# Layer-1 LayerNorm and quantisation tail on the Vector engine: `amax` reductions, `dq`/`dq_out` hand-over and the `to_int_ready` signal reordered

A Trainium2 kernel in raw Bass, reviewed for correctness before it was run.

## The reference

~~~python
import numpy as np
import jax
import jax.numpy as jnp
def _softmax(x, axis=-1):
    return jax.nn.softmax(x, axis=axis)
def _gelu(x):
    return jax.nn.gelu(x, approximate=True)
def _silu(x):
    return jax.nn.silu(x)
def _sigmoid(x):
    return jax.nn.sigmoid(x)
def _layernorm(x, axis=-1, eps=1e-05):
    m = jnp.mean(x, axis=axis, keepdims=True)
    v = jnp.var(x, axis=axis, keepdims=True)
    return (x - m) / jnp.sqrt(v + eps)
def _scatter_add(tgt, idx, src, axis=0):
    return tgt.at[idx].add(src)
def _segment_sum(src, seg, n):
    return jax.ops.segment_sum(src, seg, n)
kernel_name = 'mk_adaln_ffn_d2_seqx_r8_5ba528'
def setup_inputs(seed: int=0):
    np.random.seed(seed)
    _w = jnp.asarray
    def _rec_inputs():
        import jax
        import jax.numpy as jnp
        _rk = jax.random.key(seed)
        x = -0.000125 + 0.9999 * jax.random.normal(jax.random.fold_in(_rk, 1), (32, 128, 128), jnp.float32)
        _lenS = 128 - jax.random.randint(jax.random.fold_in(_rk, 7), (32,), 0, max(1, 128 // 4) + 1, jnp.int32)
        _lenS2 = 128 - jax.random.randint(jax.random.fold_in(_rk, 8), (32,), 0, max(1, 128 // 4) + 1, jnp.int32)
        cond_1024 = -0.00493535 + 1.00056 * jax.random.normal(jax.random.fold_in(_rk, 11), (32, 128), jnp.float32)
        return (x, cond_1024)
    x, cond_1024 = _rec_inputs()
    def _L0_cond_setup():
        import jax, jax.numpy as jnp
        import numpy as np
        INPUT_DIM = 128
        HIDDEN_DIM = 128
        CHUNK_SIZE = 4
        def _linear_params(key, fan_in, fan_out):
            kw, kb = jax.random.split(key)
            bound = 1.0 / np.sqrt(fan_in)
            W = jax.random.uniform(kw, (fan_in, fan_out), jnp.float32, -bound, bound)
            b = jax.random.uniform(kb, (fan_out,), jnp.float32, -bound, bound)
            return (W, b)
        def _gru_forward(x, h0, Wz, bz, Wr, br, Wh, bh, Wp, bp):
            B, T, D = x.shape
            t = jnp.arange(T)
            do_prop = ((t + 1) % CHUNK_SIZE == 0) & (t < T - 1)
            xs = jnp.transpose(x, (1, 0, 2))
            def step(h, inp):
                x_t, prop = inp
                comb = jnp.concatenate([x_t, h], axis=-1)
                z = jax.nn.sigmoid(comb @ Wz + bz)
                r = jax.nn.sigmoid(comb @ Wr + br)
                comb2 = jnp.concatenate([x_t, r * h], axis=-1)
                h_cand = jnp.tanh(comb2 @ Wh + bh)
                h_new = (1.0 - z) * h + z * h_cand
                h_next = jnp.where(prop, jnp.tanh(h_new @ Wp + bp), h_new)
                return (h_next, h_new)
            _, ys = jax.lax.scan(step, h0, (xs, do_prop))
            return jnp.transpose(ys, (1, 0, 2))
        key = jax.random.key(seed)
        ks = jax.random.split(key, 6)
        x = jax.random.normal(ks[0], (64, 64, INPUT_DIM), jnp.float32)
        h0 = jax.random.normal(ks[1], (64, HIDDEN_DIM), jnp.float32)
        Wz, bz = _linear_params(ks[2], INPUT_DIM + HIDDEN_DIM, HIDDEN_DIM)
        Wr, br = _linear_params(ks[3], INPUT_DIM + HIDDEN_DIM, HIDDEN_DIM)
        Wh, bh = _linear_params(ks[4], INPUT_DIM + HIDDEN_DIM, HIDDEN_DIM)
        Wp, bp = _linear_params(ks[5], HIDDEN_DIM, HIDDEN_DIM)
        return {'x': x, 'h0': h0, 'Wz': Wz, 'bz': bz, 'Wr': Wr, 'br': br, 'Wh': Wh, 'bh': bh, 'Wp': Wp, 'bp': bp}
    _L0_cond_all = _L0_cond_setup()
    _L0_cond_in = {k: v for k, v in _L0_cond_all.items() if k in ('Wz', 'bz', 'Wr', 'br', 'Wh', 'bh', 'Wp', 'bp')}
    del _L0_cond_all
    def _L0_ffn_setup():
        import jax, jax.numpy as jnp
        import numpy as np
        D = 128
        E = 12
        HS = 2 * D
        HR = 3 * D
        TAU = 1.5
        def _geglu(h):
            a, g = jnp.split(h, 2, axis=-1)
            return a * jax.nn.gelu(g, approximate=False)
        key = jax.random.key(seed)
        ks = jax.random.split(key, 12)
        def xavier(k, shape):
            fan_in, fan_out = (shape[-2], shape[-1])
            lim = jnp.sqrt(6.0 / (fan_in + fan_out))
            return jax.random.uniform(k, shape, jnp.float32, -lim, lim)
        x = jax.random.normal(ks[0], (2, 128, D), jnp.float32)
        Ws1 = xavier(ks[1], (D, 2 * HS))
        bs1 = jnp.zeros((2 * HS,), jnp.float32)
        Ws2 = xavier(ks[2], (HS, D))
        bs2 = jnp.zeros((D,), jnp.float32)
        We1 = xavier(ks[3], (E, D, 2 * HR))
        be1 = jnp.zeros((E, 2 * HR), jnp.float32)
        We2 = xavier(ks[4], (E, HR, D))
        be2 = jnp.zeros((E, D), jnp.float32)
        Wr = xavier(ks[5], (D, E))
        br = jnp.zeros((E,), jnp.float32)
        return {'x': x, 'Ws1': Ws1, 'bs1': bs1, 'Ws2': Ws2, 'bs2': bs2, 'We1': We1, 'be1': be1, 'We2': We2, 'be2': be2, 'Wr': Wr, 'br': br}
    _L0_ffn_all = _L0_ffn_setup()
    _L0_ffn_in = {k: v for k, v in _L0_ffn_all.items() if k in ('Ws1', 'bs1', 'Ws2', 'bs2', 'We1', 'be1', 'We2', 'be2', 'Wr', 'br')}
    del _L0_ffn_all
    def _L1_cond_setup():
        import jax, jax.numpy as jnp
        import numpy as np
        import math
        N, T, D, H = (64, 64, 128, 128)
        key = jax.random.key(seed)
        k1, k2, k3, k4 = jax.random.split(key, 4)
        x = jax.random.normal(k1, (N, T, D), dtype=jnp.float32)
        h0 = jax.random.normal(k2, (N, H), dtype=jnp.float32)
        Wx = jax.random.normal(k3, (D, H), dtype=jnp.float32) / math.sqrt(D)
        Wh = jax.random.normal(k4, (H, H), dtype=jnp.float32) / math.sqrt(H)
        b = jnp.zeros((H,), dtype=jnp.float32)
        return {'x': x, 'h0': h0, 'Wx': Wx, 'Wh': Wh, 'b': b}
    _L1_cond_all = _L1_cond_setup()
    _L1_cond_in = {k: v for k, v in _L1_cond_all.items() if k in ('Wx', 'Wh', 'b')}
    del _L1_cond_all
    def _L1_ffn_setup():
        import jax, jax.numpy as jnp
        import numpy as np
        EPS = 1e-05
        def layernorm(x, w, b):
            mu = jnp.mean(x, axis=-1, keepdims=True)
            var = jnp.mean(jnp.square(x - mu), axis=-1, keepdims=True)
            return (x - mu) * jax.lax.rsqrt(var + EPS) * w + b
        def act_quant_fake(x):
            scale = 127.0 / jnp.clip(jnp.max(jnp.abs(x), axis=-1, keepdims=True), EPS, None)
            return jnp.clip(jnp.round(x * scale), -128.0, 127.0) / scale
        def weight_quant_fake(w):
            scale = 1.0 / jnp.clip(jnp.mean(jnp.abs(w)), EPS, None)
            return jnp.clip(jnp.round(w * scale), -1.0, 1.0) / scale
        def bitlinear(x, w, b):
            dqx = x + jax.lax.stop_gradient(act_quant_fake(x) - x)
            dqw = w + jax.lax.stop_gradient(weight_quant_fake(w) - w)
            return jnp.einsum('btd,hd->bth', dqx, dqw) + b
        key = jax.random.key(seed)
        ks = jax.random.split(key, 5)
        dim, hidden = (128, 512)
        B, T = (8, 256)
        return {'x': jax.random.normal(ks[0], (B, T, dim), dtype=jnp.float32), 'ln1_w': jnp.ones((dim,), jnp.float32), 'ln1_b': jnp.zeros((dim,), jnp.float32), 'w1': jax.random.normal(ks[1], (hidden, dim), jnp.float32) * (1.0 / np.sqrt(dim)), 'b1': jax.random.normal(ks[2], (hidden,), jnp.float32) * 0.01, 'ln2_w': jnp.ones((hidden,), jnp.float32), 'ln2_b': jnp.zeros((hidden,), jnp.float32), 'w2': jax.random.normal(ks[3], (dim, hidden), jnp.float32) * (1.0 / np.sqrt(hidden)), 'b2': jax.random.normal(ks[4], (dim,), jnp.float32) * 0.01}
    _L1_ffn_all = _L1_ffn_setup()
    _L1_ffn_in = {k: v for k, v in _L1_ffn_all.items() if k in ('ln1_w', 'ln1_b', 'w1', 'b1', 'ln2_w', 'ln2_b', 'w2', 'b2')}
    del _L1_ffn_all
    return {'x': x, 'cond_1024': cond_1024, 'L0_cond_Wz': _L0_cond_in['Wz'], 'L0_cond_bz': _L0_cond_in['bz'], 'L0_cond_Wr': _L0_cond_in['Wr'], 'L0_cond_br': _L0_cond_in['br'], 'L0_cond_Wh': _L0_cond_in['Wh'], 'L0_cond_bh': _L0_cond_in['bh'], 'L0_cond_Wp': _L0_cond_in['Wp'], 'L0_cond_bp': _L0_cond_in['bp'], 'L0_ffn_Ws1': _L0_ffn_in['Ws1'], 'L0_ffn_bs1': _L0_ffn_in['bs1'], 'L0_ffn_Ws2': _L0_ffn_in['Ws2'], 'L0_ffn_bs2': _L0_ffn_in['bs2'], 'L0_ffn_We1': _L0_ffn_in['We1'], 'L0_ffn_be1': _L0_ffn_in['be1'], 'L0_ffn_We2': _L0_ffn_in['We2'], 'L0_ffn_be2': _L0_ffn_in['be2'], 'L0_ffn_Wr': _L0_ffn_in['Wr'], 'L0_ffn_br': _L0_ffn_in['br'], 'L1_cond_Wx': _L1_cond_in['Wx'], 'L1_cond_Wh': _L1_cond_in['Wh'], 'L1_cond_b': _L1_cond_in['b'], 'L1_ffn_ln1_w': _L1_ffn_in['ln1_w'], 'L1_ffn_ln1_b': _L1_ffn_in['ln1_b'], 'L1_ffn_w1': _L1_ffn_in['w1'], 'L1_ffn_b1': _L1_ffn_in['b1'], 'L1_ffn_ln2_w': _L1_ffn_in['ln2_w'], 'L1_ffn_ln2_b': _L1_ffn_in['ln2_b'], 'L1_ffn_w2': _L1_ffn_in['w2'], 'L1_ffn_b2': _L1_ffn_in['b2']}
def reference(x, cond_1024, L0_cond_Wz, L0_cond_bz, L0_cond_Wr, L0_cond_br, L0_cond_Wh, L0_cond_bh, L0_cond_Wp, L0_cond_bp, L0_ffn_Ws1, L0_ffn_bs1, L0_ffn_Ws2, L0_ffn_bs2, L0_ffn_We1, L0_ffn_be1, L0_ffn_We2, L0_ffn_be2, L0_ffn_Wr, L0_ffn_br, L1_cond_Wx, L1_cond_Wh, L1_cond_b, L1_ffn_ln1_w, L1_ffn_ln1_b, L1_ffn_w1, L1_ffn_b1, L1_ffn_ln2_w, L1_ffn_ln2_b, L1_ffn_w2, L1_ffn_b2):
    import jax
    import jax.numpy as jnp
    def _L0_cond_ref(x, h0, Wz, bz, Wr, br, Wh, bh, Wp, bp):
        import jax, jax.numpy as jnp
        import numpy as np
        INPUT_DIM = 128
        HIDDEN_DIM = 128
        CHUNK_SIZE = 4
        def _linear_params(key, fan_in, fan_out):
            kw, kb = jax.random.split(key)
            bound = 1.0 / np.sqrt(fan_in)
            W = jax.random.uniform(kw, (fan_in, fan_out), jnp.float32, -bound, bound)
            b = jax.random.uniform(kb, (fan_out,), jnp.float32, -bound, bound)
            return (W, b)
        def _gru_forward(x, h0, Wz, bz, Wr, br, Wh, bh, Wp, bp):
            B, T, D = x.shape
            t = jnp.arange(T)
            do_prop = ((t + 1) % CHUNK_SIZE == 0) & (t < T - 1)
            xs = jnp.transpose(x, (1, 0, 2))
            def step(h, inp):
                x_t, prop = inp
                comb = jnp.concatenate([x_t, h], axis=-1)
                z = jax.nn.sigmoid(comb @ Wz + bz)
                r = jax.nn.sigmoid(comb @ Wr + br)
                comb2 = jnp.concatenate([x_t, r * h], axis=-1)
                h_cand = jnp.tanh(comb2 @ Wh + bh)
                h_new = (1.0 - z) * h + z * h_cand
                h_next = jnp.where(prop, jnp.tanh(h_new @ Wp + bp), h_new)
                return (h_next, h_new)
            _, ys = jax.lax.scan(step, h0, (xs, do_prop))
            return jnp.transpose(ys, (1, 0, 2))
        return _gru_forward(x, h0, Wz, bz, Wr, br, Wh, bh, Wp, bp)
    def _L0_ffn_ref(x, Ws1, bs1, Ws2, bs2, We1, be1, We2, be2, Wr, br):
        import jax, jax.numpy as jnp
        import numpy as np
        D = 128
        E = 12
        HS = 2 * D
        HR = 3 * D
        TAU = 1.5
        def _geglu(h):
            a, g = jnp.split(h, 2, axis=-1)
            return a * jax.nn.gelu(g, approximate=False)
        B, T, Dm = x.shape
        xf = x.reshape(-1, Dm)
        ys = _geglu(xf @ Ws1 + bs1) @ Ws2 + bs2
        logits = (xf @ Wr + br) / TAU
        top_val, top_idx = jax.lax.top_k(logits, 2)
        top_w = jax.nn.softmax(top_val, axis=-1)
        onehot = jax.nn.one_hot(top_idx, E, dtype=x.dtype)
        w = jnp.einsum('nke,nk->ne', onehot, top_w)
        h = jnp.einsum('nd,edh->enh', xf, We1) + be1[:, None, :]
        act = _geglu(h)
        yE = jnp.einsum('enh,ehd->end', act, We2) + be2[:, None, :]
        yr = jnp.einsum('end,ne->nd', yE, w)
        return (ys + yr).reshape(B, T, Dm)
    def _L1_cond_ref(x, h0, Wx, Wh, b):
        import jax, jax.numpy as jnp
        import numpy as np
        import math
        N, T, D, H = (64, 64, 128, 128)
        xW = jnp.einsum('ntd,dh->nth', x, Wx) + b
        def step(prev_h, xw_t):
            next_h = jnp.tanh(prev_h @ Wh + xw_t)
            return (next_h, next_h)
        _, hs = jax.lax.scan(step, h0, jnp.swapaxes(xW, 0, 1))
        return jnp.swapaxes(hs, 0, 1)
    def _L1_ffn_ref(x, ln1_w, ln1_b, w1, b1, ln2_w, ln2_b, w2, b2):
        import jax, jax.numpy as jnp
        import numpy as np
        EPS = 1e-05
        def layernorm(x, w, b):
            mu = jnp.mean(x, axis=-1, keepdims=True)
            var = jnp.mean(jnp.square(x - mu), axis=-1, keepdims=True)
            return (x - mu) * jax.lax.rsqrt(var + EPS) * w + b
        def act_quant_fake(x):
            scale = 127.0 / jnp.clip(jnp.max(jnp.abs(x), axis=-1, keepdims=True), EPS, None)
            return jnp.clip(jnp.round(x * scale), -128.0, 127.0) / scale
        def weight_quant_fake(w):
            scale = 1.0 / jnp.clip(jnp.mean(jnp.abs(w)), EPS, None)
            return jnp.clip(jnp.round(w * scale), -1.0, 1.0) / scale
        def bitlinear(x, w, b):
            dqx = x + jax.lax.stop_gradient(act_quant_fake(x) - x)
            dqw = w + jax.lax.stop_gradient(weight_quant_fake(w) - w)
            return jnp.einsum('btd,hd->bth', dqx, dqw) + b
        h = layernorm(x, ln1_w, ln1_b)
        h = bitlinear(h, w1, b1)
        h = jax.nn.gelu(h, approximate=False)
        h = layernorm(h, ln2_w, ln2_b)
        out = bitlinear(h, w2, b2)
        return out
    x = x + _L0_ffn_ref(_L0_cond_ref(x, cond_1024, L0_cond_Wz, L0_cond_bz, L0_cond_Wr, L0_cond_br, L0_cond_Wh, L0_cond_bh, L0_cond_Wp, L0_cond_bp), L0_ffn_Ws1, L0_ffn_bs1, L0_ffn_Ws2, L0_ffn_bs2, L0_ffn_We1, L0_ffn_be1, L0_ffn_We2, L0_ffn_be2, L0_ffn_Wr, L0_ffn_br)
    x = x + _L1_ffn_ref(_L1_cond_ref(x, cond_1024, L1_cond_Wx, L1_cond_Wh, L1_cond_b), L1_ffn_ln1_w, L1_ffn_ln1_b, L1_ffn_w1, L1_ffn_b1, L1_ffn_ln2_w, L1_ffn_ln2_b, L1_ffn_w2, L1_ffn_b2)
    return x
_drawn_inputs = setup_inputs
def setup_inputs(seed=0):
    import zlib
    import numpy as np
    out = dict(_drawn_inputs(seed))
    spreads = {'L0_ffn_bs1': (0.0, 0.491),
     'L0_ffn_bs2': (0.0, 0.1),
     'L0_ffn_be1': (0.0, 0.62),
     'L0_ffn_be2': (0.0, 0.1),
     'L0_ffn_br': (0.0, 0.1),
     'L1_cond_b': (0.0, 0.331),
     'L1_ffn_ln1_w': (1.0, 0.2),
     'L1_ffn_ln1_b': (0.0, 0.1),
     'L1_ffn_ln2_w': (1.0, 0.2),
     'L1_ffn_ln2_b': (0.0, 0.1)}
    factors = {'L0_cond_bz': 5.453,
     'L0_cond_Wr': 5.211,
     'L0_cond_br': 8.0,
     'L0_cond_bp': 2.767,
     'L0_ffn_Ws1': 2.921,
     'L0_ffn_Ws2': 2.821,
     'L0_ffn_We1': 4.434,
     'L0_ffn_We2': 4.135,
     'L1_ffn_b1': 4.78,
     'L1_ffn_b2': 6.817}
    for name, (base, spread) in spreads.items():
        noise = np.random.default_rng([zlib.crc32(name.encode()), seed]).standard_normal(out[name].shape)
        drawn = base * np.exp(spread * noise) if base else spread * noise
        out[name] = jnp.asarray(drawn.astype(out[name].dtype))
    for name, factor in factors.items():
        out[name] = (out[name] * factor).astype(out[name].dtype)
    return out
~~~

## The kernel before

This version passed the check below.

Parts that the change does not touch are left out, as marked.

~~~python
from contextlib import ExitStack
import concourse.bass as bass
from concourse import mybir
F32 = mybir.dt.float32
BF16 = mybir.dt.bfloat16
F16 = mybir.dt.float16
I32 = mybir.dt.int32
U32 = mybir.dt.uint32
ALU = mybir.AluOpType
ACT = mybir.ActivationFunctionType
AX_X = mybir.AxisListType.X
P = 128
BATCH, STEPS, D = 32, 128, 128
TOKENS = BATCH * STEPS
QUAD = 4
QUADS = STEPS // QUAD
PAIRS = QUADS // 2
E = 12
HS, HR = 2 * D, 3 * D
TAU = 1.5
HID = 512
EPS = 1e-5
MAGIC = 12582912.0
N_SLOT_TILES = 2 * TOKENS // P + E
N_SLOT_TILES += -N_SLOT_TILES % 4
REGION = TOKENS + P
N_ROWS = E * REGION + P
# ... lines 28 to 30 left out
BR_AT = BS2_AT + D
BG_AT = BR_AT + P
N_BIAS = BG_AT + 3 * P
BIAS_ROWS = N_BIAS // P
W_SCALE = 64.0
ds = bass.ds
def valid(q, lo=0, hi=QUADS):
    return lo <= q < hi if isinstance(q, int) else True
def build(nc, x_t, x_tok, h0_t, gru_w, gru_wp, gru_bp, we1, we2, ws1, ws2, wr, bias,
          rnn_wx, rnn_wh, rnn_b, w1_t, w2_t, ln1_w, ln1_b, b1, ln2_w, ln2_b, b2, out):
    with ExitStack() as ctx:
        def sb(name, shape, dt=F32):
            return ctx.enter_context(nc.sbuf_tensor(name, shape, dt))
        def sem(name):
            return ctx.enter_context(nc.semaphore(name))
        bank = [ctx.enter_context(nc.psum_tensor(f"bank{i}", [P, 512], F32)) for i in range(8)]
        slots_in = nc.dram_tensor("slots_in", (N_ROWS, D), F32, kind="Internal").ap()
        slots_out = nc.dram_tensor("slots_out", (N_SLOT_TILES * P, D), F32, kind="Internal").ap()
# ... lines 49 to 84 left out
        ln1w_sb = sb("ln1w_sb", [P, D])
        ln1b_sb = sb("ln1b_sb", [P, D])
        b1_sb = sb("b1_sb", [P, HID])
        ln2w_sb = sb("ln2w_sb", [P, HID])
# ... lines 89 to 156 left out
        late = [xt_sb[:, i * 2 * HID:(i + 1) * 2 * HID].rearrange("q (a n) -> q a n", a=2) for i in range(4)]
        hid, gel, n2, ln2 = late
        wq_tmp = gel
        y_got = we1_sb[:, 0:2 * QUADS * D].rearrange("q (k j n) -> q k j n", k=2, j=QUADS)
# ... lines 161 to 171 left out
        better = sb("better", [P, 4])
        rsq = sb("rsq", [P, 4])
        rsq_t = sb("rsq_t", [P, 5, 4])
        amax = sb("amax", [P, 4])
        amax_e = sb("amax_e", [P, 4])
        inv = sb("inv", [P, 4])
        to_int = sb("to_int", [P, 4])
        step4 = sb("step4", [P, 4])
        dq = sb("dq", [P, 4])
        dq_out = sb("dq_out", [P, 2])
        n1 = sb("n1", [P, 2, D])
        ln1 = sb("ln1", [P, 2, D])
        qm1 = sb("qm1", [P, 2, D])
        q1 = sb("q1", [P, 2, D], BF16)
# ... lines 186 to 276 left out
        m1_done = sem("m1_done")
        m1_scaled = sem("m1_scaled")
        hid_ready = sem("hid_ready")
        gel_ready = sem("gel_ready")
# ... lines 281 to 285 left out
        to_int_ready = sem("to_int_ready")
        dq_ready = sem("dq_ready")
        o_ready = sem("o_ready")
        o_out = [sem(f"o_out{p}") for p in range(2)]
# ... lines 290 to 293 left out
        ROUTER_STEPS = 3
        W_CHUNKS = 2 * E
        PICK_STEPS = 6
# ... lines 297 to 319 left out
        def _(sp):
# ... lines 321 to 338 left out
            for dst, src in ((wx_sb, rnn_wx), (rwh_sb, rnn_wh), (rb_sb, rnn_b), (w1_raw, w1_t), (w2_raw, w2_t)):
                sp.dma_start(dst[:, :], src).then_inc(l1_in, 16)
            for dst, src in ((ln1w_sb, ln1_w), (ln1b_sb, ln1_b), (b1_sb, b1), (ln2w_sb, ln2_w),
                             (ln2b_sb, ln2_b), (b2_sb, b2)):
                sp.dma_start(dst[:, :], src.to_broadcast([P, src.shape[1]])).then_inc(l1_in, 16)
# ... lines 344 to 385 left out
        def _(pool):
# ... lines 387 to 402 left out
            pool.iota(iota_e[:, :], [[1, E]], base=0, channel_multiplier=0,
                      allow_small_or_imprecise_dtypes=True).then_inc(consts, 1)
            pool.iota(iota_t[:, :], [[1, N_SLOT_TILES]], base=0, channel_multiplier=0,
                      allow_small_or_imprecise_dtypes=True).then_inc(consts, 1)
            pool.iota(region_at[:, :], [[REGION, E]], base=0, channel_multiplier=0,
                      allow_small_or_imprecise_dtypes=True).then_inc(consts, 1)
            pool.memset(acc[:, :], 0.0).then_inc(acc_ready, 1)
            pool.wait_ge(ffn_in, 16 * 3)
# ... lines 411 to 477 left out
            for m in range(-1, PAIRS + 2):
# ... lines 479 to 484 left out
                if 0 <= m - 2 < PAIRS:
                    for p in range(2):
                        pool.wait_ge(m1_scaled, 2 * (m - 2) + p + 1)
                        pool.tensor_tensor(hid[:, p, :], hid[:, p, :], b1_sb[:, :], ALU.add).then_inc(hid_ready, 1)
                if m + 3 < PAIRS:
# ... lines 490 to 496 left out
        def _(pe):
# ... lines 498 to 507 left out
            def x_product(q, p, g):
                pe.matmul(gate_input(p, g), gx[:, g, :], xt_sb[:, ds(q * P, P)],
                          start=(g != 2), stop=False, skip_group_check=True)
            def x_bias(p, g):
                pe.matmul(gate_input(p, g), bias3[:, BG_AT + g * P:BG_AT + (g + 1) * P], scale_row[:, :],
                          start=False, stop=False, skip_group_check=True)
            def x_part(q, p, g):
                x_product(q, p, g)
                x_bias(p, g)
            def add(dst, w, v):
                return pe.matmul(dst, w, v, start=False, stop=False, skip_group_check=True)
            def add_high(dst, w, g, v):
                add(dst, w[:, 0, g, :], v[:, 0, :])
                add(dst, w[:, 1, g, :], v[:, 0, :])
            def shared_up(p, part):
                at = slice(part * HS // 2, (part + 1) * HS // 2)
                return pe.matmul(a_ps[:, at], h2[p][:, :, :], ws1_sb[:, at], start=(part == 0), stop=False,
                                 skip_group_check=True)
            def turn_h(p):
                pe.transpose(t_ps[:, 0:P], h2[p][:, :, :], ident[:, :]).then_inc(hT_done, 1)
            def logits(p):
                pe.matmul(l_ps[:, 0:E], h2[p][:, :, :], wr_sb[:, :], start=True, stop=False)
                pe.matmul(l_ps[:, 0:E], ones_b[0:3, :], bias3[:, BR_AT:BR_AT + E], start=False,
                          stop=True).then_inc(lg_done, 1)
            def shared_bias(half):
                add(a_ps[:, half * HS:(half + 1) * HS], ones_b[0:3, :],
# ... lines 534 to 619 left out
            def ranks(j):
                pe.wait_ge(any_ready, j + 1)
                at = y_ps[:, rank_at:rank_at + E]
                pe.matmul(at, before[:, :], any_q[:, :], start=True, stop=False, skip_group_check=True)
                return pe.matmul(at, ones_b[:, :], acc[:, :], start=False, stop=True, skip_group_check=True)
            def down_bias():
                pe.matmul(y_ps[:, 0:D], ones_b[0:3, :], bias3[:, BS2_AT:BS2_AT + D], start=True, stop=False,
                          skip_group_check=True)
            def shared_down(j):
                pe.wait_ge(s_at_ready, j + 1)
# ... lines 630 to 639 left out
            gru_quad(QUADS // 2 - 1, 0)
            gru_quad(QUADS // 2 - 1, 1, last=True)
            o = 1
            pe.wait_ge(h_ready, 4 * QUADS)
# ... lines 644 to 654 left out
            pe.wait_ge(wsum_ready, 2)
            pe.matmul(l_ps[:, wsum_at:wsum_at + 2], ones_f[:, :], w_abs[:, :], start=True, stop=True)\
              .then_inc(wsum_done, 1)
            pe.wait_ge(rank_ready, QUADS - 1)
            ranks(QUADS - 1).then_inc(rank_done, 1)
            pe.matmul(l_ps[:, count_at:count_at + E], ones_b[:, :], any_q[:, :], start=True, stop=False)
            pe.matmul(l_ps[:, count_at:count_at + E], ones_b[:, :], acc[:, :], start=False,
                      stop=True).then_inc(count_done, 1)
            shared_turn(QUADS - 1)
            pe.wait_ge(rank_ready, QUADS)
# ... lines 665 to 677 left out
            def expert(i, p, n):
# ... lines 679 to 691 left out
                if valid(i, 0, N_SLOT_TILES):
                    e = expert_of(n, p)
                    for half, ps in enumerate((eg_ps, ea_ps)):
# ... lines 695 to 699 left out
                        mm = pe.matmul(ps[p][:, 0:HR], scale_row[:, :], bias3[:, ds(e * (2 * HR) + (B1_AT + at), HR)],
                                       start=False, stop=True)
                        mm.then_inc(up_done, 1)
                if valid(i - 2, 0, N_SLOT_TILES):
# ... lines 704 to 708 left out
                    pe.matmul(ey_ps[p][:, 0:D], ones_b[0:3, :], bias3[:, ds(e * D + B2_AT, D)], start=False,
                              stop=True).then_inc(ey_done, 1)
            def four_experts(i):
                expert(i, 0, 0)
# ... lines 713 to 734 left out
            def rnn_x(p):
                pe.matmul(rx_ps[p][:, 0:P], wx_sb[:, :], x1_t[:, p, :], start=True, stop=False, skip_group_check=True)
            def turn_r(p):
                pe.transpose(rt_ps[:, p * P:(p + 1) * P], r_t[p][:, :, :], ident[:, :]).then_inc(rT_done, 1)
# ... lines 739 to 744 left out
            def up(i):
                pe.matmul(m1_ps[i][:, :], q1_t[:, i, :], w1_q[:, :], start=True, stop=True).then_inc(m1_done, 1)
            def down(i):
                for c in range(4):
                    mm = pe.matmul(m2_ps[:, i * P:(i + 1) * P], q2_t[:, i, c * P:(c + 1) * P],
                                   w2_q[:, c * P:(c + 1) * P], start=(c == 0), stop=(c == 3), skip_group_check=True)
                mm.then_inc(m2_done, 1)
            def layer1(m):
                for p in range(2):
                    for s in range(QUAD):
                        t = 8 * m + 4 * p + s
                        if valid(m, 0, PAIRS):
# ... lines 757 to 764 left out
                            pe.matmul(rx_ps[p][:, s * BATCH:(s + 1) * BATCH], rwh_sb[:, :], prev, start=False,
                                      stop=False, skip_group_check=True).then_inc(r_done, 1)
                        at = (p, s)
                        if at == (0, 0) and valid(m - 1, 0, PAIRS):
# ... lines 769 to 811 left out
        def _(act):
# ... lines 813 to 848 left out
            gru_quad(QUADS // 2 - 1, 0)
            gru_quad(QUADS // 2 - 1, 1, last=True)
            keep_h(QUADS - 1)
            shared_gelu(QUADS - 1)
# ... lines 853 to 892 left out
            def round1(m, p):
                act.wait_ge(to_int_ready, m + 1)
                if p == 0 and valid(m - 1, 0, PAIRS):
                    act.wait_ge(q1_ready, m)
                act.activation(qm1[:, p, :], ln1[:, p, :], ACT.Copy, bias=MAGIC,
                               scale=to_int[:, p:p + 1]).then_inc(qm1_ready, 1)
            def round2(m, p):
                act.wait_ge(to_int_ready, m + 3)
                act.activation(ln2[:, p, :], ln2[:, p, :], ACT.Copy, bias=MAGIC,
                               scale=to_int[:, 2 + p:3 + p]).then_inc(qm2_ready, 1)
            def integers2(m, p):
                act.wait_ge(qm2_ready, 2 * m + 1 + p)
                if p == 0 and valid(m - 1, 0, PAIRS):
                    act.wait_ge(q2T_done, 2 * m)
                act.activation(q2[:, p, :], ln2[:, p, :], ACT.Copy, bias=-MAGIC).then_inc(q2_ready, 1)
            def scale_m1(m, p):
                act.wait_ge(m1_done, 2 * m + p + 1)
                if p == 0:
                    act.wait_ge(dq_ready, m + 1)
                act.activation(hid[:, p, :], m1_ps[p][:, :], ACT.Copy, scale=dq[:, p:p + 1]).then_inc(m1_scaled, 1)
            def gelu(m, p):
                act.wait_ge(hid_ready, 2 * m + p + 1)
# ... lines 915 to 960 left out
        def _(dve):
# ... lines 962 to 971 left out
            dve.memset(mv[:, :, :], 1.0).then_inc(mv_init, 1)
            dve.memset(amax[:, :], 1.0).then_inc(mv_init, 1)
            dve.memset(dq[:, :], 0.0).then_inc(mv_init, 1)
            dve.wait_ge(gru_in, 16 * 4)
            for w, part, c in ((g_w[:, 1, :, :], slice(0, 3), 0.5), (wp_sb[:, :].unsqueeze(1), slice(3, 4), 0.5)):
# ... lines 977 to 1034 left out
            def router(j, p, part):
                n = ROUTER_STEPS * j
                if part == 0:
# ... lines 1038 to 1040 left out
                    dve.tensor_copy(touched[:, 0:1], lg[p][:, 0:1])
                    dve.max(top[p][:, :], lg[p][:, :]).then_inc(rt, 1)
                else:
                    dve.wait_ge(rt, n + 1)
# ... lines 1045 to 1073 left out
            for n, w in enumerate((w1_raw, w2_raw)):
                dve.tensor_reduce(w_abs[:, n:n + 1], w[:, :], AX_X, ALU.add, apply_absolute_value=True)\
                   .then_inc(wsum_ready, 1)
            shared_act(QUADS - 1)
# ... lines 1078 to 1087 left out
            dve.wait_ge(sl, 3)
            dve.tensor_scalar(cnt[:, 2, :], cnt[:, 1, :], MAGIC, None, ALU.subtract).then_inc(sl, 1)
            dve.wait_ge(sl, 4)
            dve.tensor_tensor_scan(ends[:, :], ones_e[:, :], cnt[:, 2, :], 0.0, ALU.mult, ALU.add).then_inc(sl, 1)
            dve.tensor_scalar(spare[:, :], cnt[0:1, 2, :], -float(P), float(REGION), ALU.mult, ALU.add).then_inc(sl, 1)
            dve.wait_ge(sl, 6)
            dve.tensor_tensor(past[:, :, :], ends[0:1, :].unsqueeze(1).to_broadcast([1, N_SLOT_TILES, E]),
                              iota_t[:, :].unsqueeze(2).to_broadcast([1, N_SLOT_TILES, E]), ALU.is_le).then_inc(sl, 1)
            dve.wait_ge(sl, 7)
            dve.tensor_tensor(past_spare[:, :, :], past[:, :, :],
                              spare[:, :].unsqueeze(1).to_broadcast([1, N_SLOT_TILES, E]), ALU.mult).then_inc(sl, 1)
            dve.wait_ge(sl, 8)
            dve.tensor_reduce(start_s[:, :], past_spare[:, :, :], AX_X, ALU.add).then_inc(sl, 1)
            dve.wait_ge(sl, 9)
            dve.scalar_tensor_tensor(start_f[:, :], iota_t[:, :], float(P), start_s[:, :], ALU.mult, ALU.add)\
               .then_inc(sl, 1)
            dve.wait_ge(sl, 10)
            dve.tensor_scalar(start_m[:, :], start_f[:, :], float(E * REGION), None, ALU.min).then_inc(sl, 1)
            dve.wait_ge(sl, 11)
            dve.tensor_copy(start_row[:, :], start_m[:, :]).then_inc(start_ready, 1)
            dve.tensor_reduce(eid_f[:, :], past[:, :, :], AX_X, ALU.add).then_inc(sl, 1)
            dve.wait_ge(sl, 12)
            dve.tensor_scalar(eid_m[:, :], eid_f[:, :], float(E - 1), None, ALU.min).then_inc(sl, 1)
            dve.wait_ge(sl, 13)
            dve.tensor_copy(eid[:, :], eid_m[:, :]).then_inc(eid_ready, 1)
            add_shared(QUADS - 1)
            dve.tensor_tensor(cnt[:, 3, :], ends[:, :], cnt[:, 2, :], ALU.subtract).then_inc(sl, 1)
            dve.wait_ge(sl, 14)
            dve.scalar_tensor_tensor(shift[:, :], cnt[:, 3, :], float(P), region_at[:, :], ALU.mult,
                                     ALU.subtract).then_inc(sl, 1)
            dve.wait_ge(rt, ROUTER_STEPS * QUADS)
            for k in range(2):
                dve.tensor_tensor(hot[:, k, :, :], iota_e[:, :].unsqueeze(1).to_broadcast([P, QUADS, E]),
                                  top_i[:, :, k:k + 1].to_broadcast([P, QUADS, E]), ALU.is_equal).then_inc(sl, 1)
            dve.wait_ge(sl, 17)
            for k in range(2):
                dve.tensor_tensor(picked[:, k, :, :], hot[:, k, :, :],
                                  shift[:, :].unsqueeze(1).to_broadcast([P, QUADS, E]), ALU.mult).then_inc(sl, 1)
            dve.tensor_tensor(v_gap[:, :], top_v[:, :, 0], top_v[:, :, 1], ALU.subtract).then_inc(gap_ready, 1)
            dve.wait_ge(wsum_done, 1)
            dve.tensor_scalar(w_mean[:, :], l_ps[:, wsum_at:wsum_at + 2], 1.0 / (D * HID), EPS, ALU.mult, ALU.max).then_inc(wq, 1)
            dve.wait_ge(wq, 1)
            dve.reciprocal(w_inv[:, :], w_mean[:, :]).then_inc(wq, 1)
            for n in range(2):
                dve.tensor_scalar(step4[:, 2 * n:2 * n + 2], w_mean[:, n:n + 1].to_broadcast([P, 2]), 1.0 / 127.0, None,
                                  ALU.mult).then_inc(wq, 1)
            def slot_rows():
                dve.wait_ge(sl, 19)
                dve.tensor_reduce(shift_f[:, :, :], picked[:, :, :, :], AX_X, ALU.add).then_inc(sl, 1)
                dve.wait_ge(sl, 20)
                dve.wait_ge(picks, PICK_STEPS * QUADS)
                dve.tensor_tensor(slot_f[:, :, :], shift_f[:, :, :], sent_f[:, :, :], ALU.add).then_inc(sl, 1)
                dve.wait_ge(sl, 21)
                dve.tensor_copy(slot[:, :, :], slot_f[:, :, :]).then_inc(slot_ready, 1)
                dve.wait_ge(th_ready, 1)
                dve.tensor_scalar(pick_w[:, 0, :], th[:, :], 0.5, 0.5, ALU.mult, ALU.add).then_inc(pw_ready, 1)
                dve.tensor_scalar(pick_w[:, 1, :], th[:, :], -0.5, 0.5, ALU.mult, ALU.add).then_inc(pw_ready, 1)
            def ternary(n):
                w, wq_out = ((w1_raw, w1_q), (w2_raw, w2_q))[n]
                dve.wait_ge(wq, 4 + 2 * n)
                dve.tensor_scalar(wq_tmp[:, 0, :], w[:, :], w_inv[:, n:n + 1], MAGIC, ALU.mult, ALU.add).then_inc(wq, 1)
                dve.wait_ge(wq, 5 + 2 * n)
                dve.tensor_scalar(wq_tmp[:, 1, :], wq_tmp[:, 0, :], MAGIC + 1.0, MAGIC - 1.0, ALU.min, ALU.max)\
                   .then_inc(wq, 1)
                dve.wait_ge(wq, 6 + 2 * n)
                dve.tensor_scalar(wq_out[:, :], wq_tmp[:, 1, :], MAGIC, None, ALU.subtract).then_inc(wq_ready, 1)
            def low_part(i, p):
                dve.wait_ge(xg_hi_ready, i + 1)
                dve.tensor_tensor(xg_t[p][:, 1, :], ex_ps[:, 0:P], xg_t[p][:, 0, :], ALU.subtract)\
                   .then_inc(xg_t_ready, 1)
            def expert(k, p):
                i = 2 * k + p
                if valid(i + 1, 0, N_SLOT_TILES):
                    low_part(i + 1, 1 - p)
                if valid(i, 0, N_SLOT_TILES):
                    dve.wait_ge(e_gelu, i + 1)
                    dve.wait_ge(up_done, 2 * i + 2)
                    if valid(i - 2, 0, N_SLOT_TILES):
                        dve.wait_ge(eT_done, i - 1)
                    dve.scalar_tensor_tensor(e_act[p][:, :], ea_ps[p][:, 0:HR], 1.0 / W_SCALE, e_gl[p][:, :], ALU.mult,
                                             ALU.mult).then_inc(e_act_ready, 1)
                if valid(i - 2, 0, N_SLOT_TILES):
                    dve.wait_ge(ey_done, i - 1)
                    if valid(i - 4, 0, N_SLOT_TILES):
                        dve.wait_ge(e_y_out[p], 16 * (k - 1))
                    dve.tensor_copy(e_y[p][:, :], ey_ps[p][:, 0:D]).then_inc(e_y_ready, 1)
            low_part(0, 0)
            expert(0, 0)
            slot_rows()
            expert(0, 1)
            ternary(0)
            expert(1, 0)
            ternary(1)
            expert(1, 1)
            with dve.Fori(2, N_SLOT_TILES // 2 - 1) as k:
                expert(k, 0)
                expert(k, 1)
            for i in range(N_SLOT_TILES - 2, N_SLOT_TILES + 2):
                expert(i // 2, i % 2)
            dve.wait_ge(pw_ready, 2)
            dve.wait_ge(mv_init, 3)
            dve.wait_ge(res_ready, QUADS)
            def row(j):
                return res[:, ds(j, 1), :].rearrange("q a n -> q (a n)")
            def layer1(m, at):
                has_c, has_1, has_3, has_5 = (valid(m + i, 0, PAIRS) for i in (1, -1, -3, -5))
                done = [0]
                def sig(ins):
                    ins.then_inc(dv, 1)
                    done[0] += 1
                    return done[0]
                def after(n):
                    dve.wait_ge(dv, at + n)
                def summed(p):
                    if has_c:
                        if p == 0:
                            dve.wait_ge(gathered, 64 * (m + 2))
                        dve.scalar_tensor_tensor(y_sum[:, p, :], y_got[:, 0, ds(2 * (m + 1) + p, 1), :].rearrange("q a n -> q (a n)"), pick_w[:, 0, ds(2 * (m + 1) + p, 1)],
                                                 row(2 * (m + 1) + p), ALU.mult, ALU.add)
                def combined(p):
                    if has_c:
                        if p == 0 and valid(m, 0, PAIRS):
                            dve.wait_ge(x1T_done, m + 1)
                            dve.wait_ge(x1_kept, m + 1)
                        dve.scalar_tensor_tensor(x1[:, p, :], y_got[:, 1, ds(2 * (m + 1) + p, 1), :].rearrange("q a n -> q (a n)"), pick_w[:, 1, ds(2 * (m + 1) + p, 1)],
                                                 y_sum[:, p, :], ALU.mult, ALU.add).then_inc(x1_ready, 1)
                def centred1(p):
                    if has_1:
                        ins = dve.scalar_tensor_tensor(n1[:, p, :], rt_ps[:, p * P:(p + 1) * P], mv[:, p, 0:1],
                                                       ln1w_sb[:, :], ALU.subtract, ALU.mult)
                        if p == 1:
                            ins.then_inc(n1_read, 1)
                def centred2(p):
                    if has_3:
                        ins = dve.scalar_tensor_tensor(n2[:, p, :], gel[:, p, :], mv[:, 2 + p, 0:1], ln2w_sb[:, :],
                                                       ALU.subtract, ALU.mult)
                        if p == 1:
                            ins.then_inc(n2_read, 1)
                def may_give_results():
                    if has_5:
                        dve.wait_ge(m2_done, 2 * m - 8)
                        if valid(m - 6, 0, PAIRS):
                            for p in range(2):
                                dve.wait_ge(o_out[p], 16 * (m - 5))
                def result(p):
                    if has_5:
                        dve.scalar_tensor_tensor(o_sb[p][:, :], m2_ps[:, p * P:(p + 1) * P],
                                                 dq_out[:, p:p + 1], row(2 * (m - 5) + p), ALU.mult,
                                                 ALU.add).then_inc(o_ready, 1)
                n = 0
                if has_1:
                    dve.wait_ge(rT_done, 2 * m)
                    for p in range(2):
                        n = sig(dve.bn_stats(stats[:, p, :], rt_ps[:, p * P:(p + 1) * P]))
                if has_3:
                    dve.wait_ge(gel_ready, 2 * m - 4)
                    for p in range(2):
                        n = sig(dve.bn_stats(stats[:, 2 + p, :], gel[:, p, :]))
                if has_1 or has_3:
                    summed(0)
                    after(n)
                    sig(dve.tensor_copy(touched[:, 1:2], stats[:, 0, 0:1]))
                    for i, has in ((0, has_1), (1, has_1), (2, has_3), (3, has_3)):
                        if has:
                            n = sig(dve.bn_aggr(mv[:, i, :], stats[:, i, :]))
                    summed(1)
                    after(n)
                    n = sig(dve.tensor_scalar(var_e[:, :], mv[:, :, 1], EPS, None, ALU.add))
                    combined(0)
                    after(n)
                    n = sig(dve.tensor_scalar(half_bits[:, :], var_e[:, :].bitcast(I32), 1, None, ALU.logical_shift_right))
                    combined(1)
                    after(n)
                    n = sig(dve.tensor_scalar(guess[:, :].bitcast(I32), half_bits[:, :], -1.0, float(0x5F3759DF),
                                              ALU.mult, ALU.add))
                    centred1(0)
                    after(n)
                    n = sig(dve.tensor_tensor(rsq_t[:, 0, :], guess[:, :], guess[:, :], ALU.mult))
                    centred1(1)
                    after(n)
                    n = sig(dve.tensor_tensor(rsq_t[:, 1, :], rsq_t[:, 0, :], var_e[:, :], ALU.mult))
                    if has_1 and valid(m - 2, 0, PAIRS):
                        dve.wait_ge(qm1_ready, 2 * m - 2)
                    centred2(0)
                    after(n)
                    n = sig(dve.scalar_tensor_tensor(rsq_t[:, 2, :], rsq_t[:, 1, :], -10.0 / 3.0, rsq_t[:, 1, :],
                                                     ALU.add, ALU.mult))
                    centred2(1)
                    after(n)
                    n = sig(dve.scalar_tensor_tensor(better[:, :], rsq_t[:, 2, :], 5.0, guess[:, :], ALU.add, ALU.mult))
                    after(n)
                    n = sig(dve.tensor_tensor(rsq_t[:, 3, :], better[:, :], better[:, :], ALU.mult))
                    after(n)
                    n = sig(dve.scalar_tensor_tensor(rsq_t[:, 4, :], rsq_t[:, 3, :], -27.0 / 1024.0, var_e[:, :], ALU.mult,
                                                     ALU.mult))
                    after(n)
                    n = sig(dve.scalar_tensor_tensor(rsq[:, :], rsq_t[:, 4, :], 0.5625, better[:, :], ALU.add, ALU.mult))
                    after(n)
                    for p in range(2):
                        if has_1:
                            n = sig(dve.scalar_tensor_tensor(ln1[:, p, :], n1[:, p, :], rsq[:, p:p + 1],
                                                             ln1b_sb[:, :], ALU.mult, ALU.add))
                    if has_3 and valid(m - 4, 0, PAIRS):
                        dve.wait_ge(q2_ready, 2 * m - 6)
                    for p in range(2):
                        if has_3:
                            n = sig(dve.scalar_tensor_tensor(ln2[:, p, :], n2[:, p, :], rsq[:, 2 + p:3 + p],
                                                             ln2b_sb[:, :], ALU.mult, ALU.add))
                    after(n)
                    if has_1:
                        n = sig(dve.tensor_reduce(amax[:, 0:2], ln1[:, :, :], AX_X, ALU.max, apply_absolute_value=True))
                    if has_3:
                        n = sig(dve.tensor_reduce(amax[:, 2:4], ln2[:, :, :], AX_X, ALU.max, apply_absolute_value=True))
                    may_give_results()
                    after(n)
                    n = sig(dve.tensor_scalar(amax_e[:, :], amax[:, :], EPS, None, ALU.max))
                    result(0)
                    after(n)
                    n = sig(dve.reciprocal(inv[:, :], amax_e[:, :]))
                    result(1)
                    after(n)
                    n = sig(dve.tensor_scalar(to_int[:, :], inv[:, :], 127.0, None, ALU.mult))
                    after(n)
                    dve.tensor_copy(touched[:, 0:1], to_int[:, 0:1]).then_inc(to_int_ready, 1)
                    n = sig(dve.tensor_copy(dq_out[:, :], dq[:, 2:4]))
                    after(n)
                    if valid(m - 2, 0, PAIRS):
                        dve.wait_ge(m1_scaled, 2 * m - 2)
                    dve.tensor_tensor(dq[:, :], amax_e[:, :], step4[:, :], ALU.mult).then_inc(dq_ready, 1)
                else:
                    if has_c and valid(m, 0, PAIRS):
                        dve.wait_ge(x1_ready, 2 * (m + 1))
                    summed(0)
                    summed(1)
                    n = sig(dve.memset(touched[:, 0:1], 0.0))
                    after(n)
                    combined(0)
                    combined(1)
                    may_give_results()
                    result(0)
                    result(1)
                    if has_5:
                        dve.wait_ge(o_ready, 2 * m - 8)
                        n = sig(dve.tensor_copy(dq_out[:, :], dq[:, 2:4]))
                        after(n)
                return done[0]
            at = 0
            for m in range(-1, 6):
                full = layer1(m, at)
                at += full
            with dve.Fori(2, (PAIRS - 1) // 3) as k:
                for i in range(3):
                    layer1(3 * k + i, at + (3 * k + i - 6) * full)
            at += (PAIRS - 7) * full
            for m in range(PAIRS - 1, PAIRS + 5):
                at += layer1(m, at)
def kernel(**inputs):
    import numpy as np
    import concourse.bacc as bacc
    from concourse import mybir as _mybir
    from concourse.bass_utils import run_bass_kernel_spmd as run
    g = {n: np.asarray(a) for n, a in inputs.items()}
    x = g["x"]
    time_major = x.transpose(1, 0, 2).reshape(TOKENS, D)
    gates = np.stack([g["L0_cond_Wz"], g["L0_cond_Wr"], g["L0_cond_Wh"]])
    gates = gates.reshape(3, 2, P, P).transpose(2, 1, 0, 3).reshape(P, 6 * P)
    def split_rows(w, parts):
        return w.reshape(parts, P, w.shape[-1]).transpose(1, 0, 2).reshape(P, -1)
    laid = {
        "x_t": time_major.T,
        "x_tok": split_rows(time_major, QUADS),
        "h0_t": g["cond_1024"].T,
        "gru_w": gates,
        "gru_wp": g["L0_cond_Wp"],
        "gru_bp": g["L0_cond_bp"][:, None],
        "we1": g["L0_ffn_We1"].transpose(1, 0, 2).reshape(P, -1),
        "we2": g["L0_ffn_We2"].reshape(E, 3, P, D).transpose(2, 0, 1, 3).reshape(P, -1),
        "ws1": g["L0_ffn_Ws1"],
        "ws2": split_rows(g["L0_ffn_Ws2"], 2),
        "wr": g["L0_ffn_Wr"],
        "bias": np.concatenate([g["L0_ffn_be1"].ravel(), g["L0_ffn_be2"].ravel(), g["L0_ffn_bs1"],
                                g["L0_ffn_bs2"], np.pad(g["L0_ffn_br"], (0, P - E)), g["L0_cond_bz"],
                                g["L0_cond_br"], g["L0_cond_bh"]]).reshape(BIAS_ROWS, P),
        "rnn_wx": g["L1_cond_Wx"],
        "rnn_wh": g["L1_cond_Wh"],
        "rnn_b": g["L1_cond_b"][:, None],
        "w1_t": g["L1_ffn_w1"].T,
        "w2_t": split_rows(g["L1_ffn_w2"].T, 4),
        "ln1_w": g["L1_ffn_ln1_w"][None, :],
        "ln1_b": g["L1_ffn_ln1_b"][None, :],
        "b1": g["L1_ffn_b1"][None, :],
        "ln2_w": g["L1_ffn_ln2_w"][None, :],
        "ln2_b": g["L1_ffn_ln2_b"][None, :],
        "b2": g["L1_ffn_b2"][None, :],
    }
    nc = bacc.Bacc("TRN2", target_bir_lowering=False, num_devices=1)
    arrays, args = {}, []
    for name, a in laid.items():
        a = np.ascontiguousarray(a)
        arrays[f"in_{name}"] = a
        args.append(nc.dram_tensor(f"in_{name}", a.shape, _mybir.dt.from_np(a.dtype), kind="ExternalInput").ap())
    args.append(nc.dram_tensor("out_0", (TOKENS, D), F32, kind="ExternalOutput").ap())
    build(nc, *args)
    r = run(nc, [arrays], core_ids=[0])
    got = r.results[0]["out_0"]
    return got.reshape(STEPS, BATCH, D).transpose(1, 0, 2)
~~~

## The change

The change shortens the dependent chain at the end of each Vector-engine `layer1` step. The maximum over `ln1` waits only for the `ln1` writes, so it runs while the `ln2` writes drain. The copy of `dq[:, 2:4]` into `dq_out` moves up into the gap after the reciprocal, and the new `dq` is computed while `to_int` completes. `to_int_ready` is then given by the last instruction of the step, and the number of `dv` increments per step stays the same.

~~~diff
--- before.py
+++ after.py
@@ -1284,37 +1284,40 @@
                     n = sig(dve.scalar_tensor_tensor(rsq[:, :], rsq_t[:, 4, :], 0.5625, better[:, :], ALU.add, ALU.mult))
                     after(n)
                     for p in range(2):
                         if has_1:
-                            n = sig(dve.scalar_tensor_tensor(ln1[:, p, :], n1[:, p, :], rsq[:, p:p + 1],
-                                                             ln1b_sb[:, :], ALU.mult, ALU.add))
+                            n = n_ln1 = sig(dve.scalar_tensor_tensor(ln1[:, p, :], n1[:, p, :], rsq[:, p:p + 1],
+                                                                     ln1b_sb[:, :], ALU.mult, ALU.add))
                     if has_3 and valid(m - 4, 0, PAIRS):
                         dve.wait_ge(q2_ready, 2 * m - 6)
                     for p in range(2):
                         if has_3:
                             n = sig(dve.scalar_tensor_tensor(ln2[:, p, :], n2[:, p, :], rsq[:, 2 + p:3 + p],
                                                              ln2b_sb[:, :], ALU.mult, ALU.add))
-                    after(n)
                     if has_1:
-                        n = sig(dve.tensor_reduce(amax[:, 0:2], ln1[:, :, :], AX_X, ALU.max, apply_absolute_value=True))
+                        after(n_ln1)
+                        n_max = sig(dve.tensor_reduce(amax[:, 0:2], ln1[:, :, :], AX_X, ALU.max,
+                                                      apply_absolute_value=True))
                     if has_3:
-                        n = sig(dve.tensor_reduce(amax[:, 2:4], ln2[:, :, :], AX_X, ALU.max, apply_absolute_value=True))
+                        after(n)
+                        n_max = sig(dve.tensor_reduce(amax[:, 2:4], ln2[:, :, :], AX_X, ALU.max,
+                                                      apply_absolute_value=True))
                     may_give_results()
-                    after(n)
+                    after(n_max)
                     n = sig(dve.tensor_scalar(amax_e[:, :], amax[:, :], EPS, None, ALU.max))
                     result(0)
                     after(n)
                     n = sig(dve.reciprocal(inv[:, :], amax_e[:, :]))
                     result(1)
+                    n_moved = sig(dve.tensor_copy(dq_out[:, :], dq[:, 2:4]))
                     after(n)
                     n = sig(dve.tensor_scalar(to_int[:, :], inv[:, :], 127.0, None, ALU.mult))
-                    after(n)
-                    dve.tensor_copy(touched[:, 0:1], to_int[:, 0:1]).then_inc(to_int_ready, 1)
-                    n = sig(dve.tensor_copy(dq_out[:, :], dq[:, 2:4]))
-                    after(n)
                     if valid(m - 2, 0, PAIRS):
                         dve.wait_ge(m1_scaled, 2 * m - 2)
+                    after(n_moved)
                     dve.tensor_tensor(dq[:, :], amax_e[:, :], step4[:, :], ALU.mult).then_inc(dq_ready, 1)
+                    after(n)
+                    dve.tensor_copy(touched[:, 0:1], to_int[:, 0:1]).then_inc(to_int_ready, 1)
                 else:
                     if has_c and valid(m, 0, PAIRS):
                         dve.wait_ge(x1_ready, 2 * (m + 1))
                     summed(0)
~~~

## The check

The check is the build for the chip, then a run in the instruction-level simulator with its race detector on. The run must end, and the outputs must be finite and agree with the reference within bounds. The ways it can end:

A. it passes
B. a data race: two accesses to the same memory (SBUF, PSUM or DRAM) that nothing orders, a PSUM bank conflict among them
C. a semaphore race: a wait that different increments can meet, or an increment or clear that is not ordered with a wait and can change what the wait sees
D. deadlock or hang: instructions wait on each other for ever, whether the build finds the cycle, the simulator stops, or the run times out
E. NaN or inf turns up in an output or on the way
F. wrong values: finite, but they differ from the reference by more than the check allows
G. a read of memory that was never written or still holds another tile's data, or an access out of bounds
H. the build refuses the kernel: no space, an operand or instruction that the hardware rules do not allow, or a check of the builder such as low-precision accumulation
I. the chip stops the program with an error

## The review, before the run

**`dq_out` (least trusted).**
- The readers are `result(0)` and `result(1)`, through `dq_out[:, p:p + 1]`. The writer is `n_moved = sig(dve.tensor_copy(dq_out[:, :], dq[:, 2:4]))`. All three are on the Vector engine.
- The new order is `amax_e`, `result(0)`, `after(n)` for `amax_e`, reciprocal, `result(1)`, then the copy. The only wait in that stretch targets `amax_e`, which was issued before `result(0)`. Neither result is known to be complete when the copy writes.
- The results signal only `o_ready`, and nothing here waits on it.
- In the old order, `to_int` was issued after `result(1)`, and `after(n)` on `to_int` stood before the copy. That wait proved both results finished.
- The `else` branch orders the same pair explicitly with `dve.wait_ge(o_ready, 2 * m - 8)`.
- `has_5` holds in this branch for m = 5 to 18, so the exposed pair first appears at m = 5 and recurs in the `Fori`.
- Program order does give the right values: the results read pair m-5, then the copy installs pair m-4. The question is only whether program order counts as ordering.
- The Trainium skill's page "VectorE: DVE Perf Modes" says the drain between Vector instructions does not replace a semaphore for a read after a write. It reports no measurement of a write after a read.
- The kernel treats write-after-read on one engine as needing a wait elsewhere. Examples are `dve.wait_ge(x1_ready, 2 * (m + 1))` before `summed` rewrites `y_sum`, and `after(n_moved)` before `dq`. In the visible code of the earlier version, no such pair was found unguarded.

**`touched[:, 0:1]`.**
- The copy from `to_int` is now the last instruction of the step.
- Step m = 18 is followed by m = 19, which takes the `else` branch with `has_c` false. Its first instruction is `dve.memset(touched[:, 0:1], 0.0)`.
- That makes two writes to the same bytes with no wait between them. Previously the `after(n)` on the `dq_out` copy came in between. This is a second unordered pair.

**`dq`.** The write follows `after(n_moved)`, so the copy has read the old value. It also follows `wait_ge(m1_scaled, 2 * m - 2)`, so `scale_m1` of pair m-2 is done. At m = 17 the wait is 32, which is every increment; at m = 18 none is needed. Safe.

**`amax`, `ln1`, `ln2`.** `after(n_ln1)` covers both `ln1` writes. The second `after(n)` covers the last `ln2` write. `n_max` names the later reduction, and the earlier one finishes before it. With only `has_1` (m = 1, 2) or only `has_3` (m = 17, 18), every name used has been set. Safe.

**`dv` counts.** The tail has ten increments before and after: four LayerNorm writes, two reductions, `amax_e`, `inv`, `to_int` and the `dq_out` copy. `full` and the loop offsets still fit. Some waits now target an increment with later ones outstanding, but all come from one engine in order. ACT already waits that way on `hid_ready`, one `p` at a time. Safe.

**Deadlock.** `to_int_ready` for step m now follows the wait for `scale_m1` of pair m-2. That work needs `dq_ready` m-1 and the matmul fed by `round1(m-2)`, which needs `to_int_ready` m-1. Both come from the previous step. A cycle would need ACT to place `round1(m-1)` or `round2(m-3)` ahead of `scale_m1(m-2, 1)`. The ACT loop is not shown, but the pipeline makes that order unlikely.

**`to_int` against ACT.** The write keeps its earlier guards on `qm1_ready` and `q2_ready`, and the `touched` copy still waits for `to_int` before signalling. Unchanged.

**Numerics, shapes, space.** No formula, operand shape or allocation changes. `dq` is zeroed and `amax` is set to 1 before use, so no unwritten read appears.

Chances: A 22%, B 66%, C 3%, D 6%, E 0.5%, F 1%, G 0.5%, H 0.5%, I 0.5%.

Forecast: B

## The result

The version failed with a data race.

~~~text
RaceCondition: Single-core race (core 0)
WRITE(dq_out) without proper synchronization with prior op READ(dq_out) which is DVE instruction #2130, but this WRITE is only synchronized with DVE instructions through #2129.
Prior Instruction I-5946 : DVE TensorScalarPtr out=[dt.float32@o_sb0_set:[[128, 128], [1, 128]]] in=[dt.float32@bank6_set:[[512, 128], [1, 128]], dt.float32@dq_out_set:[[2, 128], [1, 1]], dt.float32@res_set:[[4096, 128], [1, 128]]] op0=AluOpType.mult reverse0=False op1=AluOpType.add reverse1=False apply_transpose=False is_tensor_scalar_addr=False is_scalar_tensor_tensor=True is_tensor_tensor_scan=False negate_second_output=False  update:S[o_ready]++1
Current Instruction I-5950 : DVE TensorCopy out=[dt.float32@dq_out_set:[[2, 128], [1, 2]]] in=[dt.float32@dq_set+2:[[4, 128], [1, 2]]]  update:S[dv]++1
~~~

## The repair

A later version passed the same check. Against the failing version:

~~~diff
--- before.py
+++ after.py
@@ -1302,27 +1302,27 @@
                         n_max = sig(dve.tensor_reduce(amax[:, 2:4], ln2[:, :, :], AX_X, ALU.max,
                                                       apply_absolute_value=True))
                     may_give_results()
                     after(n_max)
                     n = sig(dve.tensor_scalar(amax_e[:, :], amax[:, :], EPS, None, ALU.max))
                     result(0)
                     after(n)
                     n = sig(dve.reciprocal(inv[:, :], amax_e[:, :]))
                     result(1)
-                    n_moved = sig(dve.tensor_copy(dq_out[:, :], dq[:, 2:4]))
                     after(n)
                     n = sig(dve.tensor_scalar(to_int[:, :], inv[:, :], 127.0, None, ALU.mult))
                     if valid(m - 2, 0, PAIRS):
                         dve.wait_ge(m1_scaled, 2 * m - 2)
-                    after(n_moved)
+                    after(n)
+                    dve.tensor_copy(touched[:, 0:1], to_int[:, 0:1]).then_inc(to_int_ready, 1)
+                    n = sig(dve.tensor_copy(dq_out[:, :], dq[:, 2:4]))
+                    after(n)
                     dve.tensor_tensor(dq[:, :], amax_e[:, :], step4[:, :], ALU.mult).then_inc(dq_ready, 1)
-                    after(n)
-                    dve.tensor_copy(touched[:, 0:1], to_int[:, 0:1]).then_inc(to_int_ready, 1)
                 else:
                     if has_c and valid(m, 0, PAIRS):
                         dve.wait_ge(x1_ready, 2 * (m + 1))
                     summed(0)
                     summed(1)
                     n = sig(dve.memset(touched[:, 0:1], 0.0))
                     after(n)
                     combined(0)
                     combined(1)
~~~

## Which parts matter

Each of these was run through the same check:

- only the part of the repair at lines 1316 to 1320 (from `after(n_moved)`) of the failing version: failed with a data race, as before

## Why

The fault is a write after a read on one engine, with no wait that covers the read. `result(p)` reads `dq_out[:, p:p + 1]` as its per-partition scalar. The change put the writer right behind the two results:

`n_moved = sig(dve.tensor_copy(dq_out[:, :], dq[:, 2:4]))`

The failing tail issues, in order:

1. the `amax_e` instruction
2. `result(0)`
3. `after(n)`
4. the reciprocal
5. `result(1)`
6. the `dq_out` copy

That `after(n)` waits for the `dv` increment of `amax_e`. It shows that everything up to and including `amax_e` has finished. `result(0)` was issued after `amax_e` and increments only `o_ready`, and nothing in this stretch waits on `o_ready`. At the copy, neither result is known to be complete.

The message has the same shape. The prior instruction, I-5946, writes `o_sb0_set` and reads `dq_out_set` with no offset, so it is `result(0)`. The wait, the reciprocal and `result(1)` take the next three places, and the copy is I-5950. The read is DVE instruction #2130 and the copy is ordered only through #2129, which is the instruction before `result(0)`, namely `amax_e`.

The trip can be counted out. The message prints an offset on `dq_set+2` and none on `res_set`. `result` reads `row(2 * (m - 5) + p)`, so row 0 means m = 5 and p = 0. That is the first trip of this branch in which `has_5` holds. `result(1)` is as exposed as `result(0)`; the message names only the earlier read.

The earlier version had a cover for this. There `to_int` was issued after `result(1)`, and the copy stood behind `after(n)` on `to_int`. Vector instructions finish in order as the detector counts them, so that single wait covered both results.

The repair deletes the early copy and puts it back behind `after(n)` on `to_int`. Those two edits remove the race on `dq_out`. They restore a real order, so they cure the fault and do not merely quiet the detector. The price is the overlap that the early copy was meant to gain.

The partial run agrees. With only the hunk that begins at `after(n_moved)`, a guarded copy is added later, but the early copy stays where it was. That still failed with a data race. The late copy and the restored order of `touched` and `dq` are therefore not enough while the early copy stays unguarded. Removing only the early copy was not run, and it would leave `after(n_moved)` naming a value that is never set.

The `n_ln1` and `n_max` waits stay in the passing version, so they are not at fault. The `m1_scaled` wait also keeps its new place ahead of the `touched` copy.

The evidence does not settle whether the moved `touched` copy races by itself. In the failing version it is the last instruction of step m = 18, and step m = 19 opens with `dve.memset(touched[:, 0:1], 0.0)` without a wait between them. The run stopped before that point, and the repair puts a wait back there. Another possible fix is also not run: keep the early copy and put `dve.wait_ge(o_ready, 2 * m - 8)` before it when `has_5` holds, as the `else` branch does.

## On a chip

Harm on a chip is not shown. The Trainium skill's page "VectorE: DVE Perf Modes" says the drain between Vector instructions is not a data-visibility fence, but the stale data it reports are reads after writes; it gives no measurement of a write overtaking an earlier instruction's read. In program order the values are right, so what is established is the checker's objection.

## The review in hindsight

The review named the fault and the letter, at 66%. The deciding step was asking what the one wait in the stretch proves: "The only wait in that stretch targets `amax_e`, which was issued before `result(0)`." The message says the same with numbers, ordered through #2129 against a read at #2130.

Two comparisons in the code supported it. The old `after(n)` on `to_int` had covered both results, and the `else` branch guards the same pair with a wait on `o_ready`. Having found that program order gives the right values, the review still asked whether program order counts as ordering. Its placing of the first exposure at m = 5 fits the offsets in the message.

Its second suspicion, the two writes of `touched[:, 0:1]` across steps 18 and 19, was neither confirmed nor refuted, because the run ended earlier. No real flaw shows.

## What to carry to other kernels

When a write is moved earlier on one engine, list the readers of its old contents and find the wait that shows each of them finished; in this check, program order on the Vector engine does not count by itself. A wait may have covered more than its own operand, because it named an instruction issued after those readers. Moving the write ahead of that wait loses the cover even when every new data dependence has a wait of its own. Readers that signal a different semaphore, as `result` does with `o_ready`, are easily left uncovered.
